# A change to a kernel

A Trainium2 kernel in raw Bass. Each change is traced through the code before it is run; then its result is given, and at the end why.

## The inputs

From the reference program:

~~~python
kernel_name = 'mk_gnn_resnorm_d1_gnn_r8_4009f9'
~~~

The reference program's inputs, by name, type and shape:

~~~text
x: float32 [12500, 128]
src: int32 [200000]
dst: int32 [200000]
L0_gnn_c1_wl: float32 [128, 128]
L0_gnn_c1_bl: float32 [128]
L0_gnn_c1_wr: float32 [128, 128]
L0_gnn_c1_br: float32 [128]
L0_gnn_c1_att: float32 [4, 32]
L0_gnn_c1_bias: float32 [128]
L0_gnn_c2_wl: float32 [128, 128]
L0_gnn_c2_bl: float32 [128]
L0_gnn_c2_wr: float32 [128, 128]
L0_gnn_c2_br: float32 [128]
L0_gnn_c2_att: float32 [4, 32]
L0_gnn_c2_bias: float32 [128]
L0_gnn_f1_w1: float32 [128, 512]
L0_gnn_f1_b1: float32 [512]
L0_gnn_f1_w2: float32 [512, 128]
L0_gnn_f1_b2: float32 [128]
L0_gnn_f2_w1: float32 [128, 512]
L0_gnn_f2_b1: float32 [512]
L0_gnn_f2_w2: float32 [512, 128]
L0_gnn_f2_b2: float32 [128]
L0_gnn_ln1_g: float32 [128]
L0_gnn_ln1_b: float32 [128]
L0_gnn_ln2_g: float32 [128]
L0_gnn_ln2_b: float32 [128]
~~~

## The kernel

This version passes the check below. Parts that the changes do not touch are left out, as marked.

~~~python
from contextlib import ExitStack
import concourse.bass as bass
from concourse import mybir
F32 = mybir.dt.float32
BF16 = mybir.dt.bfloat16
I32 = mybir.dt.int32
I16 = mybir.dt.int16
ALU = mybir.AluOpType
ACT = mybir.ActivationFunctionType
AX_X = mybir.AxisListType.X
DVE = mybir.EngineType.DVE
PE = mybir.EngineType.PE
P = 128
N = 12500
D = 128
H, C = 4, 32
F = 512
E = 200000
TILES = -(-N // P)
NP = TILES * P
CHUNKS = -(-E // P)
# ... lines 22 to 25 left out
Q = 4
NQ = G // Q
W = D + H
RING = 3
BIG = 1.0e30
RESET = -1.0e38
EPS = 1e-5
SLOPE = 0.2
SLOT = G + 1
BT = 7
BATCHES = TILES // BT
FB = F // P
assert STEPS >= CHUNKS + TILES - 1 and GROUPS * G == STEPS and BATCHES * BT == TILES
def wait(eng, sem, value):
    if isinstance(value, int) and value <= 0:
        return
    eng.wait_ge(sem, value)
def hold(eng, sem, value, passed):
    wait(eng, sem, value)
    eng.sem_inc(passed, 1)
def build(nc, a, out):
    top = ExitStack()
    with top:
        def sb(name, shape, dt):
            return top.enter_context(nc.sbuf_tensor(name, shape, dt))
        def sem(name):
            return top.enter_context(nc.semaphore(name))
        xl_table = nc.dram_tensor("xl_table", [NP, D], F32).ap()
# ... lines 54 to 58 left out
        m["sums"] = sb("sums", [P, TILES * W], F32)
# ... lines 60 to 62 left out
        m["ident"] = sb("ident", [P, P], F32)
        m["ident16"] = sb("ident16", [P, P], BF16)
        m["iota_row"] = sb("iota_row", [P, P], BF16)
        m["wproj"] = sb("wproj", [P, 2 * D], F32)
        m["bproj"] = sb("bproj", [P, 2 * D], F32)
# ... lines 68 to 78 left out
        self.work, self.at = work, 0
    def take(self, columns, dt=F32):
        size = {F32: 4, I32: 4, BF16: 2, I16: 2}[dt]
        words = -(-columns * size // 4)
        v = self.work[:, self.at:self.at + words]
        self.at += words
        assert self.at <= self.work.shape[1], self.at
        return v if dt == F32 else v.bitcast(dt)[:, 0:columns]
def prepare(nc, a, m, flag_rows, tile_of_step, tile_offsets):
    ctx = ExitStack()
    with ctx:
        def sem(name):
            return ctx.enter_context(nc.semaphore("p_" + name))
        area = Area(m["work"])
# ... lines 93 to 97 left out
        before = area.take(CHUNKS)
# ... lines 99 to 108 left out
        area2.at = prep2
# ... lines 110 to 120 left out
        turned, moved, rows_out, flags_out, v = sem("turned"), sem("moved"), sem("rows_out"), sem("flags_out"), sem("v")
# ... lines 122 to 124 left out
        def _(sp):
# ... lines 126 to 128 left out
            sp.wait_ge(tiles_out, 16)
            sp.dma_start(tiles_b, tile_of_step.rearrange("k p -> (k p)").partition_broadcast(P)).then_inc(tiles_in, 16)
            sp.wait_ge(rows_out, 1)
            sp.dma_start(tile_offsets.rearrange("a b -> (a b)").partition_broadcast(1), trow[0:1, :]).then_inc(flags_out, 16)
            sp.wait_ge(tables, 1)
            sp.dma_start(flag_rows.rearrange("(k p) f -> p k f", p=P),
                         flags.rearrange("p (k f) -> p k f", k=SB)).then_inc(flags_out, 16)
            sp.wait_ge(flags_out, 32)
        @block.gpsimd
        def _(pool):
# ... lines 139 to 141 left out
            nc.gpsimd.memset(m["ident"][:, :], 0.0).then_inc(ident0, 1)
# ... lines 143 to 146 left out
            for k in range(SB):
                for rows, name in ((src_i, "src_chunks"), (dst_i, "dst_chunks")):
                    nc.gpsimd.indirect_dma_start(
                        out=rows[:, k * P:(k + 1) * P], out_offset=None, in_=a[name],
                        in_offset=bass.IndirectOffsetOnAxis(ap=chunk_idx[:, k:k + 1], axis=0)).then_inc(gathered, 16)
            pool.wait_ge(gathered, 32 * SB)
        @block.vector
        def _(dve):
            n = [0]
            def link(ins):
                n[0] += 1
                ins.then_inc(v, 1)
                dve.wait_ge(v, n[0])
# ... lines 160 to 186 left out
            nc.vector.tensor_scalar(trow[0:1, STEPS + 2:2 * STEPS + 2], tiles_b[0:1, :], float(W), None,
                                    ALU.mult).then_inc(rows_out, 1)
# ... lines 189 to 200 left out
            nc.vector.tensor_scalar(f4[:, :, 0, :], f4[:, :, 0, :], RESET, None, ALU.mult).then_inc(tables, 1)
            nc.vector.tensor_copy(dloc_f[:, 0:1], dloc_f[:, 0:1]).then_inc(turned, 1)
            for k in range(SB):
# ... lines 204 to 206 left out
                nc.vector.tensor_copy(m["dloc"][:, c], ps[k % 2][:, P:2 * P]).then_inc(turned, 1)
        @block.tensor
        def _(pe):
            pe.wait_ge(ident0, 2)
            pe.wait_ge(stair, 1)
            nc.tensor.transpose(ps[0][0:SB, 0:P], tile_of, m["ident"][:, :]).then_inc(tT, 1)
            pe.wait_ge(tC, 1)
            for k in range(SB):
                pe.wait_ge(turned, max(1, k))
                c = slice(k * P, (k + 1) * P)
                nc.tensor.transpose(ps[k % 2][:, 0:P], src_f[:, c], m["ident"][:, :])
                nc.tensor.transpose(ps[k % 2][:, P:2 * P], dloc_f[:, c], m["ident"][:, :]).then_inc(moved, 1)
def load_projection(sp, a, m, layer, sem):
    c = f"c{layer}_"
    sp.dma_start(m["wproj"][:, 0:D], a[c + "wl"]).then_inc(sem, 16)
    sp.dma_start(m["wproj"][:, D:2 * D], a[c + "wr"]).then_inc(sem, 16)
    sp.dma_start(m["bproj"][:, 0:D], a[c + "bl"].partition_broadcast(P)).then_inc(sem, 16)
    sp.dma_start(m["bproj"][:, D:2 * D], a[c + "br"].partition_broadcast(P)).then_inc(sem, 16)
    for h in range(H):
        sp.dma_start(m["att"][h * C:(h + 1) * C, (h + 1) * G - 1:(h + 1) * G],
                     a[c + "att"][h * C:(h + 1) * C, :]).then_inc(sem, 16)
# ... lines 228 to 230 left out
def project_input(nc, a, m, xl_table):
    ctx = ExitStack()
    with ctx:
        def sem(name):
            return ctx.enter_context(nc.semaphore("i_" + name))
        area = Area(m["work"])
        xT = [area.take(BT * P) for _ in range(2)]
        both = [area.take(BT * 2 * D) for _ in range(2)]
        ps = [ctx.enter_context(nc.psum_tensor(f"i_ps{i}", [P, 512], F32)) for i in range(2)]
        w_in, x_in, att0 = sem("w_in"), [sem("x_in0"), sem("x_in1")], sem("att0")
        made, added, hi, mid, rest1, low, stored, both_free = (
            sem(s) for s in ("made", "added", "hi", "mid", "rest1", "low", "stored", "both_free"))
        block = ctx.enter_context(nc.Block())
        x3 = parts_view(m)
        @block.sync
        def _(sp):
            sp.wait_ge(att0, 1)
            load_projection(sp, a, m, 1, w_in)
            with sp.Fori(0, BATCHES // 2) as it:
                for b in range(2):
                    k = it * 2 + b
                    sp.wait_ge(made, k * BT + BT)
                    sp.dma_start(xT[b], a["xT"][:, bass.ds(k * (BT * P), BT * P)]).then_inc(x_in[b], 16)
        @block.gpsimd
        def _(pool):
            nc.gpsimd.memset(m["att"][:, :], 0.0).then_inc(att0, 1)
            with pool.Fori(0, BATCHES // 2) as it:
                for b in range(2):
                    k = it * 2 + b
                    pool.wait_ge(added, k * BT + (BT + 2))
                    pool.dma_start(xl_table[bass.ds(k * (BT * P), BT * P), :].rearrange("(t p) d -> p t d", p=P),
                                   both[b].rearrange("p (t d) -> p t d", t=BT)[:, :, 0:D]).then_inc(stored, 16)
                    pool.wait_ge(stored, k * 16 + 16)
                    pool.sem_inc(both_free, 1)
        @block.tensor
        def _(pe):
            pe.sem_inc(made, 2 * BT)
            pe.wait_ge(w_in, 16 * (4 + H))
            with pe.Fori(0, BATCHES // 2) as it:
                for b in range(2):
                    k = it * 2 + b
                    pe.wait_ge(x_in[b], it * 16 + 16)
                    for j in range(BT):
                        pe.wait_ge(added, k * BT + (j + 1))
                        nc.tensor.matmul(ps[(b * BT + j) % 2][:, 0:2 * D], xT[b][:, j * P:(j + 1) * P],
                                         m["wproj"][:, :], start=True, stop=True).then_inc(made, 1)
        @block.vector
        def _(dve):
            dve.sem_inc(added, 2)
            dve.sem_inc(both_free, 2)
            dve.sem_inc(low, 2)
            with dve.Fori(0, BATCHES // 2) as it:
                for b in range(2):
                    k = it * 2 + b
                    b3 = both[b].rearrange("p (t d) -> p t d", t=BT)
                    for j in range(BT):
                        dve.wait_ge(made, k * BT + (j + 1 + 2 * BT))
                        if j == 0:
                            dve.wait_ge(both_free, k + 1)
                            dve.wait_ge(low, k + 1)
                        nc.vector.tensor_tensor(b3[:, j, :], ps[(b * BT + j) % 2][:, 0:2 * D], m["bproj"][:, :],
                                                ALU.add).then_inc(added, 1)
                    rest = b3[:, :, D:2 * D]
                    tiles = bass.ds(k * BT, BT)
                    dve.wait_ge(hi, k + 1)
                    nc.vector.tensor_tensor(rest, rest, x3[:, tiles, 0, :], ALU.subtract).then_inc(rest1, 1)
                    dve.wait_ge(mid, k + 1)
                    nc.vector.tensor_tensor(x3[:, tiles, 2, :], rest, x3[:, tiles, 1, :], ALU.subtract).then_inc(low, 1)
        @block.scalar
        def _(act):
            with act.Fori(0, BATCHES // 2) as it:
                for b in range(2):
                    k = it * 2 + b
                    rest = both[b].rearrange("p (t d) -> p t d", t=BT)[:, :, D:2 * D]
                    tiles = bass.ds(k * BT, BT)
                    act.wait_ge(added, k * BT + (BT + 2))
                    nc.scalar.copy(x3[:, tiles, 0, :], rest).then_inc(hi, 1)
                    act.wait_ge(rest1, k + 1)
                    nc.scalar.copy(x3[:, tiles, 1, :], rest).then_inc(mid, 1)
def edges(nc, a, m, layer, xl_table, flag_rows, tile_offsets):
    ctx = ExitStack()
    with ctx:
        sems = []
        def sem(name):
            sems.append(nc.alloc_semaphore(f"e{layer}_{name}"))
            return sems[-1]
        def pb(name):
            return ctx.enter_context(nc.psum_tensor(f"e{layer}_{name}", [P, 512], F32))
        area = Area(m["work"])
# ... lines 320 to 338 left out
        rest = area.take(H * G)
# ... lines 340 to 351 left out
        gathered = [[sem(f"gathered{b}_{q}") for q in range(NQ)] for b in range(RING)]
        control = [sem(f"control{b}") for b in range(RING)]
        idx_ready = sem("idx_ready")
        sel_built, selT_turned, selT_made = sem("sel_built"), sem("selT_turned"), sem("selT_made")
        z_summed, z_scaled, z_rect, z_scored = sem("z_summed"), sem("z_scaled"), sem("z_rect"), sem("z_scored")
        scores_kept, last_made, last_turned = sem("scores_kept"), sem("last_made"), sem("last_turned")
        last_split, sel32_made = sem("last_split"), sem("sel32_made")
        found_made, mx_made, mx_picked, chain = sem("found_made"), sem("mx_made"), sem("mx_picked"), sem("chain")
        grow_in, grown, diff_made, weights = sem("grow_in"), sem("grown"), sem("diff_made"), sem("weights")
        messages, summed, folded, zeroed = sem("messages"), sem("summed"), sem("folded"), sem("zeroed")
        passed, scanned, reset_made = sem("passed"), sem("scanned"), sem("reset_made")
        LEAD = 6
        CHAIN = 15
# ... lines 365 to 387 left out
        def _(sp):
            def load(g, r, b):
                wait(sp, folded, g * FOLDS + (1 - 3) * FOLDS)
                for k in range(H + 1):
                    sp.dma_start(flags[b][k * G:(k + 1) * G, :],
                                 flag_rows[bass.ds(g * G, G), :]).then_inc(control[b], 16)
# ... lines 394 to 399 left out
        def _(pool):
            def gather(g, r, b):
                hold(pool, idx_ready, g + 1, passed)
                for s in range(G):
# ... lines 404 to 409 left out
                    ).then_inc(gathered[b][s // Q], 16)
            over_groups(pool, gather, 3, GROUPS)
        @block.tensor
        def _(pe):
            ident = m["ident"]
            ident16 = m["ident16"]
            def turn_sel(g, b, half):
                n = g * 2 + half
                pe.wait_ge(sel_built, g * G + (half + 1) * (G // 2))
                wait(pe, selT_made, n)
# ... lines 420 to 423 left out
            def sum_z(g, r, b, q, tiles):
# ... lines 425 to 427 left out
                wait(pe, z_rect, n - 1)
                for k in range(Q):
                    s = q * Q + k
                    zs = z_ps[q % 2][:, k * P:(k + 1) * P]
                    nc.tensor.matmul(zs, xg[b][:, s, 0:D], ident[:, :], is_transpose=True, start=True, stop=False)
                    for i in range(3):
                        last_i = nc.tensor.matmul(zs, m["xr3"][:, bass.ds(tiles[s % (G // 2)] + i * D, D)], selT[b][:, s, :],
                                                  start=False, stop=(i == 2))
                last_i.then_inc(z_summed, 1)
            def score(g, q):
                n = g * NQ + q
                pe.wait_ge(z_rect, n + 1)
                for k in range(Q):
                    s = q * Q + k
# ... lines 442 to 445 left out
            def weigh(g, b, p):
# ... lines 447 to 449 left out
                wait(pe, folded, g * FOLDS + (2 * p - 3) if p >= 3 else (g - 1) * FOLDS + (G - 3 + 2 * p))
                for s in (2 * p, 2 * p + 1):
                    i = nc.tensor.matmul(o_ps[(b * (G // 2) + p) % 3][:, (s % 2) * W:(s % 2 + 1) * W], sel32[:, s, :],
                                         xg[b][:, s, :], start=True, stop=True)
                i.then_inc(summed, 1)
            def load_tiles(g, r, b, half):
                hold(pe, control[b], r * CONTROL + CONTROL, passed)
                _, tiles = nc.values_load_multi_w_load_instructions(
                    offs[b][0:1, 1 + half * (G // 2):1 + (half + 1) * (G // 2)], engines=(PE,), min_val=0,
                    max_val=(TILES - 1) * 3 * D,
                    skip_runtime_bounds_check_because="the tile is held below TILES")
                return tiles
            def body(g, r, b, new=True, old=True, ahead=True):
                h, c = g - 1, (b + RING - 1) % RING
                g1, r1, b1 = g + 1, r + (b + 1) // RING, (b + 1) % RING
                if old:
                    pe.wait_ge(last_split, h + 1)
                    for s in range(G):
                        cols = slice(s * 3 * (H + 1), (s + 1) * 3 * (H + 1))
                        i = nc.tensor.matmul(seen_ps[:, cols], sel[c][:, s, :], last3[:, cols],
                                             start=True, stop=True)
                    i.then_inc(found_made, 1)
                if new:
                    tiles = load_tiles(g, r, b, 1)
                    sum_z(g, r, b, 2, tiles)
                    score(g, 1)
                if ahead:
                    turn_sel(g1, b1, 0)
                if old:
                    pe.wait_ge(scores_kept, h + 1)
                    hold(pe, mx_made, h + 1, passed)
                    nc.tensor.transpose(scoresT_ps, scores[0:G * H, :], ident[0:G * H, 0:G * H])
                    for s in range(G):
                        i = nc.tensor.matmul(mx_ps[:, s * 3 * H:(s + 1) * 3 * H], selT[c][:, s, :],
                                             mx3[:, s * 3 * H:(s + 1) * 3 * H], start=True, stop=True)
                    i.then_inc(mx_picked, 1)
                if new:
                    sum_z(g, r, b, 3, tiles)
                if ahead:
                    tiles = load_tiles(g1, r1, b1, 0)
                if new:
                    score(g, 2)
# ... lines 492 to 500 stand in the diff
                if new:
                    pe.wait_ge(last_made, g + 1)
                    nc.tensor.transpose(lastT_ps, last[0:G * (H + 1), :], ident[0:G * (H + 1), 0:G * (H + 1)]
                                        ).then_inc(last_turned, 1)
                if ahead:
                    turn_sel(g1, b1, 1)
                    pe.wait_ge(scores_kept, g + 1)
                    score(g1, 0)
            tiles = load_tiles(0, 0, 0, 0)
            turn_sel(0, 0, 0)
            for q in range(2):
                sum_z(0, 0, 0, q, tiles)
            turn_sel(0, 0, 1)
            score(0, 0)
            over_iterations(pe, body)
        @block.scalar
        def _(act):
            def make_idx(g, b):
                nc.scalar.copy(idx[b], m["srcs"][:, bass.ds(g * G, G)]).then_inc(idx_ready, 1)
            def keep_selT(g, b, half):
                act.wait_ge(selT_turned, g * 2 + (half + 1))
                nc.scalar.copy(selT[b][:, half * (G // 2):(half + 1) * (G // 2), :],
                               t_ps[:, :].rearrange("p (s e) -> p s e", e=P)).then_inc(selT_made, 1)
            def scale_z(g, q):
                n = g * NQ + q
                act.wait_ge(z_summed, n + 1)
                wait(act, z_scored, n - 1)
                nc.scalar.activation(z[q % 2], z_ps[q % 2][:, :], ACT.Copy, scale=SLOPE).then_inc(z_scaled, 1)
            def widen_sel(g, b, q):
                wait(act, summed, (g - 1) * (G // 2) + 2 * (q + 1))
                nc.scalar.copy(sel32[:, q * Q:(q + 1) * Q, :], sel[b][:, q * Q:(q + 1) * Q, :]
                               ).then_inc(sel32_made, 1)
            def body(g, r, b, new=True, old=True, ahead=True):
                h, c = g - 1, (b + RING - 1) % RING
                g1, b1 = g + 1, (b + 1) % RING
                if ahead:
                    make_idx(g + 2, (b + 2) % RING)
                if old:
                    widen_sel(h, c, 0)
                    widen_sel(h, c, 1)
                if new:
                    scale_z(g, 2)
                if ahead:
                    keep_selT(g1, b1, 0)
                if old:
                    act.wait_ge(grow_in, h + 1)
                    nc.scalar.activation(grow[:, H:2 * H], grow[:, 0:H], ACT.Exp).then_inc(grown, 1)
                    act.wait_ge(diff_made, h + 1)
                    nc.scalar.activation(xg[c][:, :, D:W], diff.rearrange("p (s h) -> p s h", h=H),
                                         ACT.Exp).then_inc(weights, 1)
                if new:
                    scale_z(g, 3)
                if old:
                    widen_sel(h, c, 2)
                if ahead:
                    scale_z(g1, 0)
                if old:
                    widen_sel(h, c, 3)
                if ahead:
                    scale_z(g1, 1)
                if new:
                    act.wait_ge(last_made, g + 1)
                    nc.scalar.copy(scores[0:G * H, :], score_ps[0:G * H, 0:P]).then_inc(scores_kept, 1)
                if ahead:
                    keep_selT(g1, b1, 1)
# ... lines 566 to 573 left out
        def _(dve):
# ... lines 575 to 583 left out
            def build_sel(g, b, s):
                nc.vector.tensor_scalar(sel[b][:, s, :], m["iota_row"][:, :],
                                        m["dloc"][:, bass.ds(g * G + s, 1)], None, ALU.is_equal).then_inc(sel_built, 1)
# ... lines 587 to 589 left out
            def body(g, r, b, new=True, old=True, ahead=True):
                h, c = g - 1, (b + RING - 1) % RING
                done = [0]
                def mark(ins):
                    done[0] += 1
                    ins.then_inc(chain, 1)
                def settle():
                    dve.wait_ge(chain, h * CHAIN + done[0])
# ... lines 598 to 602 left out
                def link(ins):
                    mark(ins)
                    build(min(1, G - built[0]))
                    settle()
                if old:
# ... lines 608 to 611 left out
                    nc.vector.tensor_tensor(last4[:, 2], lrest3, last4[:, 1], ALU.subtract).then_inc(last_split, 1)
# ... lines 613 to 625 left out
                    nc.vector.tensor_tensor(grow[:, 0:H], found3[:, :, 0], upmax3[:, :, 0],
                                            ALU.subtract).then_inc(grow_in, 1)
# ... lines 628 to 630 left out
                    nc.vector.tensor_tensor(mx4[:, 2], rest3, mx4[:, 1], ALU.subtract).then_inc(mx_made, 1)
# ... lines 632 to 637 left out
                if old:
                    _, tiles = nc.values_load_multi_w_load_instructions(
# ... lines 640 to 650 left out
                    wait(dve, folded, h * FOLDS)
                    carried = m["sums"][:, bass.ds(tiles[0], W)]
# ... lines 653 to 655 left out
                    nc.vector.tensor_tensor(carried[:, D:W], carried[:, D:W], grow[:, H:2 * H],
                                            ALU.mult).then_inc(folded, 1)
                    dve.wait_ge(weights, h + 1)
                def weight_messages(s):
                    x3 = xg[c][:, s, 0:D].rearrange("p (h c) -> p h c", h=H)
                    nc.vector.tensor_tensor(x3, x3, xg[c][:, s, D:W].unsqueeze(2).to_broadcast([P, H, C]),
                                            ALU.mult).then_inc(messages, 1)
                def fold(s):
# ... lines 664 to 666 left out
                    to = m["sums"][:, bass.ds(tiles[s + 1], W)]
                    nc.vector.tensor_tensor(to, to, o_ps[(c * (G // 2) + s // 2) % 3][:, (s % 2) * W:(s % 2 + 1) * W],
                                            ALU.add).then_inc(folded, 1)
# ... lines 670 to 673 left out
                if new:
                    rectify(g, 3)
                for s in range(G):
# ... lines 677 to 680 left out
                    if ahead and s == 10:
                        rectify(g + 1, 0)
                    if new and s == 11:
                        dve.wait_ge(control[b], r * CONTROL + CONTROL)
                        dve.wait_ge(z_scored, g * NQ + NQ)
                        nc.vector.tensor_tensor_scan(running[0:G * H, :], flags[b][0:G * H, 0:P],
                                                     score_ps[0:G * H, 0:P], RESET, ALU.add, ALU.max
                                                     ).then_inc(scanned, 1)
                    if new and s == 13:
                        dve.wait_ge(scanned, g + 1)
                        nc.vector.tensor_tensor(last[0:G * (H + 1), :], running[0:G * (H + 1), :],
                                                flags[b][0:G * (H + 1), P:2 * P], ALU.mult).then_inc(last_made, 1)
                    if new and s == 12:
                        nc.vector.tensor_copy(reset3[:, :, 1:SLOT],
                                              r0[:, bass.ds(g * G, G)].unsqueeze(1).to_broadcast([P, H, G])
                                              ).then_inc(reset_made, 1)
                    if s in (12, 14):
                        build(min(2, G - built[0]))
                if ahead:
                    build(G - built[0])
                    rectify(g + 1, 1)
                assert not old or done[0] == CHAIN, done[0]
            nc.vector.memset(m["sums"][:, :], 0.0).then_inc(zeroed, 1)
            nc.vector.memset(found, -BIG).then_inc(zeroed, 1)
            nc.vector.memset(running, 1.0).then_inc(zeroed, 1)
            nc.vector.memset(reset, RESET).then_inc(zeroed, 1)
            for s in range(G):
                build_sel(0, 0, s)
            dve.wait_ge(zeroed, 4)
            rectify(0, 0)
            rectify(0, 1)
            over_iterations(dve, body)
    nc.clear_and_free_semaphores(sems)
    nc.all_engine_barrier()
def dense(nc, a, m, layer, xl_table, out):
    final = out is not None
    ctx = ExitStack()
    with ctx:
        def sem(name):
            return ctx.enter_context(nc.semaphore(f"d{layer}_{name}"))
# ... lines 721 to 732 stand in the diff
        rows = area.take(4 * D).rearrange("p (k d) -> p k d", k=4)
        den = area.take(BT * H)
        stats = area.take(BT * 6)
# ... lines 736 to 759 stand in the diff
            sp.dma_start(w2, a[f_ + "w2"].rearrange("(f p) d -> p f d", p=P)).then_inc(weights_in, 16)
            sp.dma_start(b1, a[f_ + "b1"]).then_inc(weights_in, 16)
            for k, name in enumerate((f"c{layer}_bias", f_ + "b2", l_ + "g", l_ + "b")):
# ... lines 763 to 921 stand in the diff
    from concourse.bass_utils import run_bass_kernel_spmd
    given = {k.removeprefix("L0_gnn_"): np.asarray(v) for k, v in inputs.items()}
    x = np.zeros((NP, D), np.float32)
    x[:N] = given["x"]
    src = np.zeros(((CHUNKS + 1) * P,), np.int32)
    dst = np.full(((CHUNKS + 1) * P,), NP - 1, np.int32)
    src[:E], dst[:E] = given["src"], given["dst"]
    src, dst = src.reshape(-1, P), dst.reshape(-1, P)
    arrays = {"x": x, "xT": np.ascontiguousarray(x.T), "src_chunks": src, "dst_chunks": dst,
              "last_dst": np.ascontiguousarray(dst[:CHUNKS, P - 1])}
    for k, v in given.items():
        if k in ("x", "src", "dst"):
            continue
        if k.endswith("_att"):
            v = v.reshape(H * C, 1)
        elif k.endswith("_b1"):
            v = np.ascontiguousarray(v.reshape(FB, P).T)
        arrays[k] = v
    nc = bacc.Bacc("TRN2", target_bir_lowering=False, num_devices=1)
    a = {k: nc.dram_tensor("in_" + k, v.shape, mybir.dt.from_np(v.dtype), kind="ExternalInput").ap()
         for k, v in arrays.items()}
    out = nc.dram_tensor("out", [NP, D], F32, kind="ExternalOutput").ap()
    build(nc, a, out)
    r = run_bass_kernel_spmd(nc, [{"in_" + k: v for k, v in arrays.items()}], core_ids=[0])
    return r.results[0]["out"][:N]
~~~

## The check

Each version is built for the chip and then run in the instruction-level simulator with its race detector on. The run must end, and the outputs must be finite and agree with the reference within bounds. A version can fail by a data race, a semaphore race, a deadlock, NaN or inf, wrong values, a read of memory that it has not written, or a refusal by the build. The simulator fills memory that was never written with NaN and refuses most reads of bytes that still belong to an earlier tile. The race detector takes semaphore waits and drains, with what follows from them, as order. Queue order serves between TensorE's matmuls and transposes, except in the row-tile case below; on another engine it does not order a compute instruction's write after an earlier compute instruction's read, whatever the distance. It also counts as data races, when nothing orders them, two engines on one PSUM bank and 32-partition quadrant, reads included; two matmuls from different row tiles of one tiling mode into one bank and quadrant; and two Pool instructions in which different Q7 cores both read or both write the same 16 partitions, the cores being counted from each operand's start partition. A wait on an engine's compute instruction covers its earlier compute instructions. Most reads of SBUF or PSUM bytes last written under another tensor's name are refused, padding included.

## Change 1, to the kernel above

~~~diff
--- before.py
+++ after.py
@@ -492,9 +492,9 @@
                 for p in range(G // 2):
                     if old:
                         weigh(h, c, p)
-                    if ahead and p == 0:
+                    if ahead and p == 2:
                         sum_z(g1, r1, b1, 0, tiles)
-                    if new and p == 2:
+                    if new and p == 3:
                         score(g, 3)
                     if ahead and p == 4:
                         sum_z(g1, r1, b1, 1, tiles)
@@ -721,12 +721,10 @@
         area = Area(m["work"])
         B = BT * P
         h = area.take(B)
+        h_b2 = [area.take(B) for _ in range(2)]
         hT = area.take(B)
-        u = area.take(FB * Q * P).rearrange("p (f n) -> p f n", f=FB)
-        y = area.take(B)
-        yT = area.take(B)
-        xres = area.take(B)
-        both = area.take(BT * 2 * D)
+        u = [area.take(FB * Q * P).rearrange("p (f n) -> p f n", f=FB) for _ in range(2)]
+        y = [area.take(B) for _ in range(2)]
         w1 = area.take(F)
         w2 = area.take(F).rearrange("p (f d) -> p f d", f=FB)
         b1 = area.take(FB)
@@ -736,24 +734,51 @@
         norm = area.take(BT * 2)
         dev = area.take(BT)
         eps = area.take(1)
-        turn_ps = [ctx.enter_context(nc.psum_tensor(f"d{layer}_t{i}", [P, 512], F32)) for i in range(2)]
-        u_ps = [ctx.enter_context(nc.psum_tensor(f"d{layer}_u{i}", [P, 512], F32)) for i in range(FB)]
+        if final:
+            x_beta = [area.take(B) for _ in range(2)]
+        else:
+            yT = area.take(B)
+            both = [area.take(BT * 2 * D) for _ in range(2)]
+        turn_ps = ctx.enter_context(nc.psum_tensor(f"d{layer}_t", [P, 512], F32))
+        u_ps = [ctx.enter_context(nc.psum_tensor(f"d{layer}_u{i}", [P, 512], F32)) for i in range(3)]
         y_ps = [ctx.enter_context(nc.psum_tensor(f"d{layer}_y{i}", [P, 512], F32)) for i in range(2)]
+        p_ps = [ctx.enter_context(nc.psum_tensor(f"d{layer}_p{i}", [P, 512], F32)) for i in range(2)]
         HALVES = ((0, Q), (Q, BT))
-        names = ("weights_in", "x_in", "h_made", "h_turned", "hT_kept", "u_made", "u_kept", "y_made", "y_added",
-                 "chain", "var_made", "dev_made", "normed", "y_turned", "yT_kept", "projected", "added",
-                 "hi", "rest1", "mid", "low", "stored", "att0", "passed", "y_free")
-        (weights_in, x_in, h_made, h_turned, hT_kept, u_made, u_kept, y_made, y_added, chain, var_made, dev_made,
-         normed, y_turned, yT_kept, projected, added, hi, rest1, mid, low, stored, att0, passed, y_free) = (sem(s) for s in names)
-        CHAIN = 3 + 3 + 4 + (3 if final else 0)
+        PAIRS = -(-BT // 2)
+        names = ("weights_in", "h_made", "h_b2_made", "turned", "turn_kept", "u_made", "u_kept", "y_made", "y_added",
+                 "chain", "normed", "var_made", "dev_made", "projected", "added", "hi", "rest1", "mid", "low", "stored", "x_beta_made", "passed", "h_chain")
+        (weights_in, h_made, h_b2_made, turned, turn_kept, u_made, u_kept, y_made, y_added, chain, normed, var_made, dev_made,
+         projected, added, hi, rest1, mid, low, stored, x_beta_made, passed, h_chain) = (sem(s) for s in names)
+        x_in = [sem(f"x_in{b}") for b in range(2)]
+        CHAIN = 7 if final else 4
         NORMS = 2 if final else 1
-        LOADS = 16 * 7
+        H_CHAIN = 3
+        LOADS = 16 * (7 + (0 if final else 4 + H))
         block = ctx.enter_context(nc.Block())
         x3 = parts_view(m)
         sums3 = m["sums"][:, :].rearrange("p (t w) -> p t w", w=W)
         f_, l_ = f"f{layer}_", f"ln{layer}_"
+        def tiles_of(v):
+            return v.rearrange("p (t d) -> p t d", t=BT)
         def rows_of(dram, k):
             return dram[bass.ds(k * B, B), :].rearrange("(t p) d -> p t d", p=P)
+        def h_turn(j, n):
+            if final or isinstance(j, int) and j < 2:
+                return j * 2 + (n + 1)
+            return (j - 1) * 4 + (4 if n else 1)
+        def y_turn(j, n):
+            if isinstance(j, int) and j == BATCHES - 1:
+                return (BATCHES - 1) * 4 + 3 + n
+            return (j + 1) * 4 + (n + (1 if isinstance(j, int) and j == BATCHES - 2 else 2))
+        def over_batches(eng, body):
+            body(0, 0, 0, before=False)
+            body(1, 0, 1)
+            with eng.Fori(0, BATCHES // 2 - 2) as it:
+                for b in range(2):
+                    body(it * 2 + (2 + b), it + 1, b)
+            body(BATCHES - 2, BATCHES // 2 - 1, 0, after2=False)
+            body(BATCHES - 1, BATCHES // 2 - 1, 1, after=False, after2=False)
+            body(BATCHES, BATCHES // 2, 0, new=False, after=False, after2=False)
         @block.sync
         def _(sp):
             sp.dma_start(w1, a[f_ + "w1"]).then_inc(weights_in, 16)
@@ -763,159 +788,235 @@
                 sp.dma_start(rows[:, k, :], a[name].partition_broadcast(P)).then_inc(weights_in, 16)
             if not final:
                 load_projection(sp, a, m, 2, weights_in)
-            else:
-                with sp.Fori(0, BATCHES) as k:
-                    sp.wait_ge(h_made, k + 1)
-                    sp.dma_start(xres.rearrange("p (t d) -> p t d", t=BT), rows_of(a["x"], k)).then_inc(x_in, 16)
+            if final:
+                for k in range(2):
+                    sp.dma_start(tiles_of(x_beta[k]), rows_of(a["x"], k)).then_inc(x_in[k], 16)
+            def body(k, r, b, before=True, new=True, after=True, after2=True):
+                if final and new:
+                    sp.wait_ge(normed, k + 1)
+                    sp.dma_start(rows_of(out, k), tiles_of(y[b])).then_inc(stored, 16)
+                    if after2:
+                        sp.dma_start(tiles_of(x_beta[b]), rows_of(a["x"], k + 2)).then_inc(x_in[b], 16)
+                elif not final and before:
+                    sp.wait_ge(added, k * PAIRS)
+                    sp.dma_start(rows_of(xl_table, k - 1), tiles_of(both[1 - b])[:, :, 0:D]).then_inc(stored, 16)
+            over_batches(sp, body)
+            sp.wait_ge(stored, BATCHES * 16)
         @block.gpsimd
         def _(pool):
-            with pool.Fori(0, BATCHES) as k:
+            def add_b2(k, b):
+                pool.wait_ge(h_made, k + 1)
+                nc.gpsimd.tensor_tensor(tiles_of(h_b2[b]), tiles_of(h), rows[:, 1, :].unsqueeze(1).to_broadcast(
+                    [P, BT, D]), ALU.add).then_inc(h_b2_made, 1)
+            def add_beta(k, r, b):
+                pool.wait_ge(x_in[b], r * 16 + 16)
+                nc.gpsimd.tensor_tensor(tiles_of(x_beta[b]), tiles_of(x_beta[b]), rows[:, 3, :].unsqueeze(1).to_broadcast(
+                    [P, BT, D]), ALU.add).then_inc(x_beta_made, 1)
+            def split(j, b):
+                rest = tiles_of(both[b])[:, :, D:2 * D]
+                tiles = bass.ds(j * BT, BT)
+                hold(pool, added, j * PAIRS + PAIRS, passed)
+                nc.gpsimd.tensor_copy(x3[:, tiles, 0, :], rest).then_inc(hi, 1)
+                hold(pool, hi, j + 1, passed)
+                nc.gpsimd.tensor_tensor(rest, rest, x3[:, tiles, 0, :], ALU.subtract).then_inc(rest1, 1)
+                hold(pool, rest1, j + 1, passed)
+                nc.gpsimd.tensor_copy(x3[:, tiles, 1, :], rest).then_inc(mid, 1)
+                hold(pool, mid, j + 1, passed)
+                nc.gpsimd.tensor_tensor(x3[:, tiles, 2, :], rest, x3[:, tiles, 1, :], ALU.subtract).then_inc(low, 1)
+            def body(k, r, b, before=True, new=True, after=True, after2=True):
+                if before and not final:
+                    split(k - 1, 1 - b)
+                if after2:
+                    add_b2(k + 2, b)
+                    if final:
+                        add_beta(k + 2, r + 1, b)
+            pool.wait_ge(weights_in, LOADS)
+            for k in range(2):
+                add_b2(k, k)
                 if final:
-                    pool.wait_ge(normed, k * NORMS + NORMS)
-                    pool.dma_start(rows_of(out, k), y.rearrange("p (t d) -> p t d", t=BT)).then_inc(stored, 16)
-                else:
-                    pool.wait_ge(added, k * BT + BT)
-                    pool.dma_start(rows_of(xl_table, k),
-                                   both.rearrange("p (t d) -> p t d", t=BT)[:, :, 0:D]).then_inc(stored, 16)
-                pool.wait_ge(stored, k * 16 + 16)
-                pool.sem_inc(y_free, 1)
+                    add_beta(k, 0, k)
+            over_batches(pool, body)
         @block.tensor
         def _(pe):
             ident = m["ident"][:, :]
-            pe.wait_ge(weights_in, LOADS + (0 if final else 16 * (4 + H)))
-            def turn(src, done):
-                for n, (lo, hi_) in enumerate(HALVES):
-                    for j in range(lo, hi_):
-                        i = nc.tensor.transpose(turn_ps[n][:, (j - lo) * P:(j - lo + 1) * P],
-                                                src[:, j * P:(j + 1) * P], ident)
-                    i.then_inc(done, 1)
-            with pe.Fori(0, BATCHES) as k:
-                pe.wait_ge(h_made, k + 1)
-                turn(h, h_turned)
-                for n, (lo, hi_) in enumerate(HALVES):
-                    cols = slice(lo * P, hi_ * P)
-                    pe.wait_ge(hT_kept, k * 2 + (n + 1))
+            pe.wait_ge(weights_in, LOADS)
+            def turn(src, n, count):
+                wait(pe, turn_kept, count - 1)
+                lo, hi_ = HALVES[n]
+                for j in range(lo, hi_):
+                    i = nc.tensor.transpose(turn_ps[:, (j - lo) * P:(j - lo + 1) * P], src[:, j * P:(j + 1) * P], ident)
+                i.then_inc(turned, 1)
+            def first(k, n):
+                lo, hi_ = HALVES[n]
+                pe.wait_ge(turn_kept, h_turn(k, n))
+                for f in range(FB):
+                    i = n * FB + f
+                    before = (k * 2 * FB + (i - 2)) if i >= 3 else (k - 1) * 2 * FB + (6 if i == 2 else 7 + i)
+                    wait(pe, u_kept, before)
+                    nc.tensor.matmul(u_ps[i % 3][:, 0:(hi_ - lo) * P], w1[:, f * P:(f + 1) * P],
+                                     hT[:, lo * P:hi_ * P], start=True, stop=True).then_inc(u_made, 1)
+            def second(k, n):
+                lo, hi_ = HALVES[n]
+                wait(pe, y_added, (k - 1) * 2 + (n + 1))
+                pe.wait_ge(u_kept, k * 2 * FB + (n * FB + FB))
+                for j in range(lo, hi_):
+                    at = slice((j - lo) * P, (j - lo + 1) * P)
                     for f in range(FB):
-                        if n:
-                            pe.wait_ge(u_kept, k * 2 * FB + (f + 1))
-                        nc.tensor.matmul(u_ps[f][:, 0:(hi_ - lo) * P], w1[:, f * P:(f + 1) * P], hT[:, cols],
-                                         start=True, stop=True).then_inc(u_made, 1)
-                    pe.wait_ge(u_kept, k * 2 * FB + (n * FB + FB))
-                    for j in range(lo, hi_):
-                        at = slice((j - lo) * P, (j - lo + 1) * P)
-                        for f in range(FB):
-                            i = nc.tensor.matmul(y_ps[n][:, at], u[:, f, at], w2[:, f, :],
-                                                 start=(f == 0), stop=(f == FB - 1))
-                    i.then_inc(y_made, 1)
-                if not final:
-                    pe.wait_ge(normed, k + 1)
-                    turn(y, y_turned)
-                    pe.wait_ge(yT_kept, k * 2 + 2)
-                    for j in range(BT):
-                        i = nc.tensor.matmul(u_ps[j % FB][:, (j // FB) * 2 * D:(j // FB + 1) * 2 * D],
-                                             yT[:, j * P:(j + 1) * P], m["wproj"][:, :], start=True, stop=True)
-                    i.then_inc(projected, 1)
+                        i = nc.tensor.matmul(y_ps[n][:, at], u[n][:, f, at], w2[:, f, :],
+                                             start=(f == 0), stop=(f == FB - 1))
+                i.then_inc(y_made, 1)
+            def project(j, p):
+                wait(pe, added, j * PAIRS + (p - 1))
+                pe.wait_ge(turn_kept, y_turn(j, 0 if p < 2 else 1))
+                for t in range(2 * p, min(2 * p + 2, BT)):
+                    i = nc.tensor.matmul(p_ps[p % 2][:, (t % 2) * 2 * D:(t % 2 + 1) * 2 * D], yT[:, t * P:(t + 1) * P],
+                                         m["wproj"][:, :], start=True, stop=True)
+                i.then_inc(projected, 1)
+            def body(k, r, b, before=True, new=True, after=True, after2=True):
+                before = before and not final
+                if new:
+                    first(k, 0)
+                if after:
+                    pe.wait_ge(h_made, k + 2)
+                    turn(h, 0, h_turn(k + 1, 0))
+                if new:
+                    second(k, 0)
+                    first(k, 1)
+                if before:
+                    hold(pe, normed, k, passed)
+                    turn(y[1 - b], 0, y_turn(k - 1, 0))
+                if new:
+                    second(k, 1)
+                if before:
+                    turn(y[1 - b], 1, y_turn(k - 1, 1))
+                    project(k - 1, 0)
+                    project(k - 1, 1)
+                if after:
+                    turn(h, 1, h_turn(k + 1, 1))
+                if before:
+                    project(k - 1, 2)
+                    project(k - 1, 3)
+            pe.wait_ge(h_made, 1)
+            turn(h, 0, 1)
+            turn(h, 1, 2)
+            over_batches(pe, body)
         @block.scalar
         def _(act):
-            act.wait_ge(weights_in, LOADS + (0 if final else 16 * (4 + H)))
-            with act.Fori(0, BATCHES) as k:
-                for n, (lo, hi_) in enumerate(HALVES):
-                    act.wait_ge(h_turned, k * 2 + (n + 1))
-                    nc.scalar.copy(hT[:, lo * P:hi_ * P], turn_ps[n][:, 0:(hi_ - lo) * P]).then_inc(hT_kept, 1)
-                for n, (lo, hi_) in enumerate(HALVES):
-                    if n:
-                        act.wait_ge(y_made, k * 2 + 1)
-                    for f in range(FB):
-                        act.wait_ge(u_made, k * 2 * FB + (n * FB + f + 1))
-                        nc.scalar.activation(u[:, f, 0:(hi_ - lo) * P], u_ps[f][:, 0:(hi_ - lo) * P], ACT.Relu,
-                                             bias=b1[:, f:f + 1]).then_inc(u_kept, 1)
-                for r in range(NORMS):
-                    act.wait_ge(var_made, k * NORMS + (r + 1))
-                    nc.scalar.activation(dev, norm[:, 1:2 * BT:2], ACT.Sqrt, bias=eps).then_inc(dev_made, 1)
-                if not final:
-                    for n, (lo, hi_) in enumerate(HALVES):
-                        act.wait_ge(y_turned, k * 2 + (n + 1))
-                        nc.scalar.copy(yT[:, lo * P:hi_ * P], turn_ps[n][:, 0:(hi_ - lo) * P]).then_inc(yT_kept, 1)
-                    rest = both.rearrange("p (t d) -> p t d", t=BT)[:, :, D:2 * D]
-                    tiles = bass.ds(k * BT, BT)
-                    act.wait_ge(added, k * BT + BT)
-                    nc.scalar.copy(x3[:, tiles, 0, :], rest).then_inc(hi, 1)
-                    act.wait_ge(rest1, k + 1)
-                    nc.scalar.copy(x3[:, tiles, 1, :], rest).then_inc(mid, 1)
+            act.wait_ge(weights_in, LOADS)
+            def keep(to, n, count):
+                lo, hi_ = HALVES[n]
+                act.wait_ge(turned, count)
+                nc.scalar.copy(to[:, lo * P:hi_ * P], turn_ps[:, 0:(hi_ - lo) * P]).then_inc(turn_kept, 1)
+            def relu(k, n):
+                lo, hi_ = HALVES[n]
+                for f in range(FB):
+                    i = n * FB + f
+                    act.wait_ge(u_made, k * 2 * FB + (i + 1))
+                    nc.scalar.activation(u[n][:, f, 0:(hi_ - lo) * P], u_ps[i % 3][:, 0:(hi_ - lo) * P], ACT.Relu,
+                                         bias=b1[:, f:f + 1]).then_inc(u_kept, 1)
+            def deviate(j, r):
+                act.wait_ge(var_made, j * NORMS + (r + 1))
+                nc.scalar.activation(dev, norm[:, 1:2 * BT:2], ACT.Sqrt, bias=eps).then_inc(dev_made, 1)
+            def body(k, r, b, before=True, new=True, after=True, after2=True):
+                if new:
+                    relu(k, 0)
+                if after:
+                    keep(hT, 0, h_turn(k + 1, 0))
+                if before:
+                    deviate(k - 1, 0)
+                if new:
+                    relu(k, 1)
+                if before and final:
+                    deviate(k - 1, 1)
+                if before and not final:
+                    keep(yT, 0, y_turn(k - 1, 0))
+                    keep(yT, 1, y_turn(k - 1, 1))
+                if after:
+                    keep(hT, 1, h_turn(k + 1, 1))
+            keep(hT, 0, 1)
+            keep(hT, 1, 2)
+            over_batches(act, body)
         @block.vector
         def _(dve):
-            nc.vector.memset(eps, EPS).then_inc(att0, 1)
-            dve.sem_inc(y_free, 1)
-            dve.wait_ge(att0, 1)
-            dve.wait_ge(weights_in, LOADS + (0 if final else 16 * (4 + H)))
-            h3 = h.rearrange("p (t d) -> p t d", t=BT)
-            y3 = y.rearrange("p (t d) -> p t d", t=BT)
+            nc.vector.memset(eps, EPS)
+            dve.wait_ge(weights_in, LOADS)
             norm3 = norm.rearrange("p (t k) -> p t k", k=2)
+            den3 = den.rearrange("p (t h) -> p t h", h=H)
             def all_tiles(k):
                 return rows[:, k, :].unsqueeze(1).to_broadcast([P, BT, D])
-            with dve.Fori(0, BATCHES) as k:
+            def make_h(k):
                 done = [0]
+                def link(ins):
+                    done[0] += 1
+                    ins.then_inc(h_chain, 1)
+                    dve.wait_ge(h_chain, k * H_CHAIN + done[0])
+                sums = sums3[:, bass.ds(k * BT, BT), :]
+                link(nc.vector.tensor_scalar(den3, sums[:, :, D:W], 1e-16, None, ALU.add))
+                link(nc.vector.reciprocal(den, den))
+                wait(dve, h_b2_made, k)
+                wait(dve, turned, h_turn(k - 1, 1))
+                link(nc.vector.tensor_tensor(
+                    h.rearrange("p (t h c) -> p t h c", t=BT, h=H),
+                    sums[:, :, 0:D].rearrange("p t (h c) -> p t h c", h=H),
+                    den3.unsqueeze(3).to_broadcast([P, BT, H, C]), ALU.mult))
+                nc.vector.tensor_tensor(tiles_of(h), tiles_of(h), all_tiles(0), ALU.add).then_inc(h_made, 1)
+            def body(k, _, b, before=True, new=True, after=True, after2=True):
+                done = [0]
+                yb, y3 = y[b], tiles_of(y[b])
                 def link(ins):
                     done[0] += 1
                     ins.then_inc(chain, 1)
                     dve.wait_ge(chain, k * CHAIN + done[0])
-                def normalize(r, affine):
+                def standardize(r):
                     for j in range(BT):
                         i = nc.vector.bn_stats(stats[:, j * 6:(j + 1) * 6], y3[:, j, :])
                     link(i)
                     dve.sem_inc(passed, 1)
-                    for j in range(BT - 1):
-                        nc.vector.bn_aggr(norm3[:, j, :], stats[:, j * 6:(j + 1) * 6])
-                    nc.vector.bn_aggr(norm3[:, BT - 1, :], stats[:, (BT - 1) * 6:BT * 6]).then_inc(var_made, 1)
+                    for j in range(BT):
+                        i = nc.vector.bn_aggr(norm3[:, j, :], stats[:, j * 6:(j + 1) * 6])
+                    i.then_inc(var_made, 1)
                     dve.wait_ge(var_made, k * NORMS + (r + 1))
                     dve.wait_ge(dev_made, k * NORMS + (r + 1))
                     link(nc.vector.reciprocal(dev, dev))
                     for j in range(BT):
-                        ins = nc.vector.tensor_scalar(y3[:, j, :], y3[:, j, :], norm3[:, j, 0:1], dev[:, j:j + 1],
-                                                      ALU.subtract, ALU.mult)
-                    if not affine:
-                        ins.then_inc(normed, 1)
+                        i = nc.vector.tensor_scalar(y3[:, j, :], y3[:, j, :], norm3[:, j, 0:1], dev[:, j:j + 1],
+                                                    ALU.subtract, ALU.mult)
+                    return i
+                if new:
+                    if final:
+                        wait(dve, stored, (k - 1) * 16)
+                    dve.wait_ge(h_b2_made, k + 1)
+                    for n, (lo, hi_) in enumerate(HALVES):
+                        dve.wait_ge(y_made, k * 2 + (n + 1))
+                        nc.vector.tensor_tensor(yb[:, lo * P:hi_ * P], y_ps[n][:, 0:(hi_ - lo) * P],
+                                                h_b2[b][:, lo * P:hi_ * P], ALU.add).then_inc(y_added, 1)
+                if before and not final:
+                    j = k - 1
+                    wait(dve, stored, (j - 1) * 16)
+                    wait(dve, low, j - 1)
+                    for p in range(PAIRS):
+                        dve.wait_ge(projected, j * PAIRS + (p + 1))
+                        t = min(2, BT - 2 * p)
+                        nc.vector.tensor_tensor(
+                            tiles_of(both[1 - b])[:, 2 * p:2 * p + t, :],
+                            p_ps[p % 2][:, 0:t * 2 * D].rearrange("p (t d) -> p t d", t=t),
+                            m["bproj"][:, :].unsqueeze(1).to_broadcast([P, t, 2 * D]), ALU.add).then_inc(added, 1)
+                if after2:
+                    make_h(k + 2)
+                if new:
+                    dve.wait_ge(y_added, k * 2 + 2)
+                    link(standardize(0))
+                    link(nc.vector.tensor_tensor(y3, y3, all_tiles(2), ALU.mult))
+                    if final:
+                        dve.wait_ge(x_beta_made, k + 1)
+                        link(nc.vector.tensor_tensor(yb, yb, x_beta[b], ALU.add))
+                        standardize(1).then_inc(normed, 1)
                     else:
-                        link(ins)
-                        link(nc.vector.tensor_tensor(y3, y3, all_tiles(2), ALU.mult))
                         nc.vector.tensor_tensor(y3, y3, all_tiles(3), ALU.add).then_inc(normed, 1)
-                sums = sums3[:, bass.ds(k * BT, BT), :]
-                den3 = den.rearrange("p (t h) -> p t h", h=H)
-                link(nc.vector.tensor_scalar(den3, sums[:, :, D:W], 1e-16, None, ALU.add))
-                link(nc.vector.reciprocal(den, den))
-                link(nc.vector.tensor_tensor(
-                    h.rearrange("p (t h c) -> p t h c", t=BT, h=H),
-                    sums[:, :, 0:D].rearrange("p t (h c) -> p t h c", h=H),
-                    den3.unsqueeze(3).to_broadcast([P, BT, H, C]), ALU.mult))
-                nc.vector.tensor_tensor(h3, h3, all_tiles(0), ALU.add).then_inc(h_made, 1)
-                if final:
-                    dve.wait_ge(y_free, k + 1)
-                for n, (lo, hi_) in enumerate(HALVES):
-                    dve.wait_ge(y_made, k * 2 + (n + 1))
-                    link(nc.vector.tensor_tensor(y[:, lo * P:hi_ * P], y_ps[n][:, 0:(hi_ - lo) * P],
-                                                 h[:, lo * P:hi_ * P], ALU.add))
-                link(nc.vector.tensor_tensor(y3, y3, all_tiles(1), ALU.add))
-                normalize(0, True)
-                if final:
-                    dve.wait_ge(normed, k * NORMS + 1)
-                    dve.wait_ge(x_in, k * 16 + 16)
-                    link(nc.vector.tensor_tensor(y, y, xres, ALU.add))
-                    normalize(1, False)
-                else:
-                    dve.wait_ge(projected, k + 1)
-                    b3 = both.rearrange("p (t d) -> p t d", t=BT)
-                    for j in range(BT):
-                        nc.vector.tensor_tensor(b3[:, j, :], u_ps[j % FB][:, (j // FB) * 2 * D:(j // FB + 1) * 2 * D],
-                                                m["bproj"][:, :], ALU.add).then_inc(added, 1)
-                    rest = b3[:, :, D:2 * D]
-                    tiles = bass.ds(k * BT, BT)
-                    dve.wait_ge(hi, k + 1)
-                    nc.vector.tensor_tensor(rest, rest, x3[:, tiles, 0, :], ALU.subtract).then_inc(rest1, 1)
-                    dve.wait_ge(mid, k + 1)
-                    nc.vector.tensor_tensor(x3[:, tiles, 2, :], rest, x3[:, tiles, 1, :], ALU.subtract).then_inc(low, 1)
-                    dve.wait_ge(low, k + 1)
-                    dve.wait_ge(stored, k * 16 + 16)
-                assert done[0] == CHAIN, (done[0], CHAIN)
+                    assert done[0] == CHAIN, done[0]
+            make_h(0)
+            make_h(1)
+            over_batches(dve, body)
 def kernel(**inputs):
     import numpy as np
     import concourse.bacc as bacc
~~~

### Trace

1. Hunks in order.
 - Edge phase, TensorE: `sum_z(g1, r1, b1, 0, tiles)` moves from p 0 to p 2, and `score(g, 3)` from p 2 to p 3. This touches `z_ps`, `z_rect`, `z_scored`.
 - Dense buffers: `h_b2`, `u`, `y`, and `both` or `x_beta` are doubled. PSUM becomes `turn_ps` 1, `u_ps` 3, `y_ps` 2, `p_ps` 2.
 - Dense semaphores, `h_turn`, `y_turn` and `over_batches` are new.
 - SP now does the stores. Pool adds b2 and beta and does the split. TensorE, ScalarE and VectorE are pipelined over batches.

2. Can the edge move deadlock? VectorE needs `sum_z(g+1, 0)` for `rectify(g + 1, 0)` at s == 10 and all scores of g at s == 11. TensorE reaches p 2 after `weigh` waits for `folded` at g-relative count 2*2-3 = 1, and p 3 at count 3. These are far earlier folds. ScalarE's `scale_z(g1, 0)` waits `z_scored` n-1, which is `score(g, 2)`, issued before the loop. `scale_z(g1, 1)` needs `score(g, 3)` at p 3, ahead of `sum_z(g1, 1)` at p 4. No cycle appears. Part of the fold code is left out, so its exact lag is not visible.

3. Space: 1+3+2+2 = 8 PSUM banks of 2 KiB, exactly the eight there are. The SBUF area size is left out, so its total cannot be formed.

4. Turn counts, layer 1. TILES = 98, BATCHES = 14, so the loop covers k = 2..11, with 0, 1, 12, 13, 14 outside.
 - The preface uses 1, 2. Body 0 turns h(1) at 3, 4: `h_turn(1, n)` = 2+n+1.
 - Body 1 does h(2,0) = 5, y(0) = 6, 7, h(2,1) = 8; the formulas give 4+1, 4+2, 4+3, 4+4.
 - Body 12: 49, 50, 51, 52. Body 13 has no h turn: y(12) = 53, 54, by the BATCHES-2 case. Body 14: y(13) = 55, 56, by the last case.
 - ScalarE keeps in the same order (h0, y0, y1, h1), and `wait(pe, turn_kept, count - 1)` serializes the single `turn_ps`.

5. `u_ps` reuse: i = 0..7 uses banks 0,1,2,0,1,2,0,1. For i >= 3 the required keep is i-3, count 8k+i-2, as written. For i = 0, 1 the previous batch's 6, 7 need 8(k-1)+7 and +8; for i = 2 the previous 5 needs +6. All match. `u[n]` is rewritten by `relu(k, n)` only after `u_made` from `first(k, n)`, which TensorE issues after `second(k-1, n)`; matmuls complete in program order.

6. Is `h` overwritten too early? `make_h(k)` waits `h_b2_made` k and `turned` at `h_turn(k - 1, 1)` before its multiply, covering Pool's read and TensorE's read. `h_b2[b]` is rewritten after `h_made` k+3, an increment that VectorE issues after the y adds of k. That closes the read by VectorE.

7. Does the pipeline cycle? In body k TensorE waits `normed` k, made in VectorE body k-1. That needs `deviate(k-1)`, which on ScalarE follows `relu(k, 0)` and `keep(hT, 0, ...)`. TensorE reaches both before the `normed` wait: `first(k, 0)`, then `turn` on `h_made` k+2, which `make_h(k+1)` supplies in VectorE body k-1 before `standardize`. It advances. For projection, `added` j*4+p-1 covers the bank used by p-2.

8. VectorE chain: layer 1 has 2 links in `standardize`, then 1, then 1 = 4. Final has 3+1+1+2 = 7. Both match CHAIN. A final batch's `norm` reads are followed by `y_added` and other waits before `norm` is rewritten.

9. `x_in`: one semaphore per buffer. The load for k+2 follows `normed` k+1, hence `x_beta_made` and the earlier load. The waits r*16+16 see only one outstanding load each; this closes.

10. `stored` is a single semaphore for all stores of the layer. SP, layer 1: `sp.wait_ge(added, k * PAIRS)` then `sp.dma_start(rows_of(xl_table, k - 1), ...).then_inc(stored, 16)`, with no wait on `stored` between stores. The removed code had `pool.wait_ge(stored, k * 16 + 16)` after each one. Can two be in flight when VectorE waits?
 - Body 1: VectorE adds j = 0, `added` = 4; SP issues store 0 from `both[0]`.
 - Body 2: j = 1, `added` = 8; SP issues store 1 from `both[1]`, whether or not store 0 has landed.
 - Body 3: j = 2; VectorE runs `wait(dve, stored, (j - 1) * 16)`, value 16, before overwriting `both[0]`. It wants store 0, but store 1 may already be out.
 So 16 can be made of increments from store 0 and store 1 together.

11. Does queue order rescue it? Both stores are on SP's queue. The Trainium skill's DMA page says that completion is not FIFO per issuing engine, that up to 16 engines post their own +1, and that two in-flight DMAs sharing a semaphore can let a wait for the earlier one pass early. No other wait covers store 0: `low` >= 1 concerns Pool's split of the other columns, and `projected` concerns TensorE. The suspicion stands.

12. Final layer: `wait(dve, stored, (k - 1) * 16)` at k = 2 asks for 16 while store 1 may be issued after `normed` = 2, already given at the end of body 1. It has the same shape, guarding `y[0]`. The closing `sp.wait_ge(stored, BATCHES * 16)` is a full total and is sound.

13. Pool split: each step holds on the previous increment, all operands start at partition 0, and none is in PSUM. `rest` is columns D:2D, while the store reads 0:D. No conflict.

14. Weighing: counts, banks and progress hold on the printed lines. The weak point is `stored`: an intermediate threshold with two outstanding DMAs, first at body 3 of layer 1. The order follows from the code, not from timing, so a detector of ambiguous waits should flag it there. The overwrite of `both[0]` under store 0 is the memory consequence and comes after the ambiguous wait. The forecast is a semaphore race. The remaining doubt is whether same-queue stores are taken as completing in order.

Verdict before the run: it fails with a semaphore race (chance of passing: 17 in 100).

### Result

The version failed with a semaphore race.

~~~text
SemaphoreRace: DVE (I-9740) waits for semaphore $146 d1_stored >= 16, which can be met by SP (I-8441) (incremented it to 16) and also by SP (I-8462) (incremented it to 32): on hardware the wait may pass after either.
~~~

## Trying a fix

Step 10 found this fault, and step 12 found its twin in the final layer. The message is DVE (I-9740) wanting `d1_stored` >= 16, with SP (I-8441) reaching 16 and SP (I-8462) reaching 32 unordered. A repair can count each buffer's stores alone.

~~~diff
--- before.py
+++ after.py
@@ -747,8 +747,9 @@
         PAIRS = -(-BT // 2)
         names = ("weights_in", "h_made", "h_b2_made", "turned", "turn_kept", "u_made", "u_kept", "y_made", "y_added",
-                 "chain", "normed", "var_made", "dev_made", "projected", "added", "hi", "rest1", "mid", "low", "stored", "x_beta_made", "passed", "h_chain")
+                 "chain", "normed", "var_made", "dev_made", "projected", "added", "hi", "rest1", "mid", "low", "x_beta_made", "passed", "h_chain")
         (weights_in, h_made, h_b2_made, turned, turn_kept, u_made, u_kept, y_made, y_added, chain, normed, var_made, dev_made,
-         projected, added, hi, rest1, mid, low, stored, x_beta_made, passed, h_chain) = (sem(s) for s in names)
+         projected, added, hi, rest1, mid, low, x_beta_made, passed, h_chain) = (sem(s) for s in names)
         x_in = [sem(f"x_in{b}") for b in range(2)]
+        stored = [sem(f"stored{b}") for b in range(2)]
         CHAIN = 7 if final else 4
         NORMS = 2 if final else 1
@@ -795,12 +796,13 @@
                 if final and new:
                     sp.wait_ge(normed, k + 1)
-                    sp.dma_start(rows_of(out, k), tiles_of(y[b])).then_inc(stored, 16)
+                    sp.dma_start(rows_of(out, k), tiles_of(y[b])).then_inc(stored[b], 16)
                     if after2:
                         sp.dma_start(tiles_of(x_beta[b]), rows_of(a["x"], k + 2)).then_inc(x_in[b], 16)
                 elif not final and before:
                     sp.wait_ge(added, k * PAIRS)
-                    sp.dma_start(rows_of(xl_table, k - 1), tiles_of(both[1 - b])[:, :, 0:D]).then_inc(stored, 16)
+                    sp.dma_start(rows_of(xl_table, k - 1), tiles_of(both[1 - b])[:, :, 0:D]).then_inc(stored[1 - b], 16)
             over_batches(sp, body)
-            sp.wait_ge(stored, BATCHES * 16)
+            for b in range(2):
+                sp.wait_ge(stored[b], BATCHES // 2 * 16)
         @block.gpsimd
         def _(pool):
@@ -961,5 +963,5 @@
                     den3.unsqueeze(3).to_broadcast([P, BT, H, C]), ALU.mult))
                 nc.vector.tensor_tensor(tiles_of(h), tiles_of(h), all_tiles(0), ALU.add).then_inc(h_made, 1)
-            def body(k, _, b, before=True, new=True, after=True, after2=True):
+            def body(k, r, b, before=True, new=True, after=True, after2=True):
                 done = [0]
                 yb, y3 = y[b], tiles_of(y[b])
@@ -985,5 +987,5 @@
                 if new:
                     if final:
-                        wait(dve, stored, (k - 1) * 16)
+                        wait(dve, stored[b], r * 16)
                     dve.wait_ge(h_b2_made, k + 1)
                     for n, (lo, hi_) in enumerate(HALVES):
@@ -993,5 +995,5 @@
                 if before and not final:
                     j = k - 1
-                    wait(dve, stored, (j - 1) * 16)
+                    wait(dve, stored[1 - b], (r - 1 + b) * 16)
                     wait(dve, low, j - 1)
                     for p in range(PAIRS):
~~~

With k = 2r + b, the final layer has r earlier stores from `y[b]`, and layer 1 has r - 1 + b from `both[1 - b]`. The next store on either semaphore follows VectorE's wait through `normed` or `added`, so only one is outstanding. Fourteen stores split into seven and seven for the closing waits. One semaphore is added. The new counts look exact; the main risk is a second fault hidden behind the first, notably in the final layer or the left-out edge code. Chance of passing: 85 in 100.

The patched version passed the check.

The pass confirms a semaphore per buffer with its own count; it is a cure, since each wait now counts the stores of one buffer, of which at most one is outstanding (not run on a chip). No ordering beyond that need is added: two stores can still be in flight, one per buffer. It costs one more semaphore in each layer. The final layer's hunk was not tested alone. No second fault showed, and no other printed place needs mending.

## Why change 1 failed

The rule is the one on the Trainium skill's DMA page: up to 16 engines finish independently, so a later DMA's increments can fill an earlier one's count. Before the change, a wait on `stored` after every store kept one outstanding. By that page a chip can be harmed too: `both[0]` could be overwritten while store 0 still reads it, putting wrong rows in `xl_table` (not run).

The trace in hindsight. Steps 10 and 11 decided it, with the right buffer, body and value.

Step 2 is false at "g-relative count 2*2-3 = 1": p = 2 is below 3, so `weigh` takes the else branch, `(g - 1) * FOLDS + (G - 3 + 2 * p)`, which is G + 1 in the previous group. Count 3 for p = 3 is right, and the no-cycle finding is unaffected.

Step 14's doubt, whether same-queue stores count as completing in order, is settled: the checker does not take them so. Step 12's final-layer twin is real by the same rule (not run on its own), and the patched version removes it with `wait(dve, stored[b], r * 16)`. Steps 2 and 3 met left-out lines; the patched version passes with the edge move and the space layout untouched.

To carry over. When a change double-buffers DMA stores and drops the wait after each one, check every intermediate wait on their completion semaphore: if a later store that the wait does not count is ordered neither after the wait nor after the increments that it counts, the wait is ambiguous. A semaphore and count per buffer removes that and keeps two stores in flight; waiting for each store before issuing the next is also sound, but keeps only one.
